# A change to a kernel

A Trainium2 kernel in raw Bass. Each change is traced through the code before it is run; then its result is given, and at the end why.

## The inputs

From the reference program:

~~~python
kernel_name = 'mk_xattn_ffn_d4_seqx_r8_a8e6a6'
~~~

The reference program's inputs, by name, type and shape:

~~~text
x: float32 [4, 512, 128]
ctx_1024: float32 [4, 77, 128]
mask_1xSxS2_ff0: float32 [1, 512, 77]
mask_BxSxS2_bk0: bool [4, 512, 77]
L0_xattn_fm_w: float32 [8, 8]
L0_xattn_fm_b: float32 [8]
L0_xattn_fc_w: float32 [128, 256]
L0_xattn_fc_b: float32 [128]
L0_ffn_Wg: float32 [128, 8]
L0_ffn_Ws1: float32 [128, 256]
L0_ffn_Ws3: float32 [128, 256]
L0_ffn_Ws2: float32 [256, 128]
L0_ffn_We1: float32 [8, 128, 256]
L0_ffn_We3: float32 [8, 128, 256]
L0_ffn_We2: float32 [8, 256, 128]
L1_xattn_Wq: float32 [128, 128]
L1_xattn_bq: float32 [128]
L1_xattn_Wk: float32 [128, 128]
L1_xattn_bk: float32 [128]
L1_xattn_Wv: float32 [128, 128]
L1_xattn_bv: float32 [128]
L1_xattn_Wo: float32 [128, 128]
L1_xattn_bo: float32 [128]
L1_ffn_gate_w: float32 [8, 128]
L1_ffn_gate_b: float32 [8]
L1_ffn_w1: float32 [8, 128, 512]
L1_ffn_b1: float32 [8, 512]
L1_ffn_w2: float32 [8, 512, 128]
L1_ffn_b2: float32 [8, 128]
L2_xattn_kernel_q: float32 [1, 1, 128, 128]
L2_xattn_kernel_k: float32 [1, 1, 128, 128]
L2_xattn_kernel_v: float32 [1, 1, 128, 128]
L2_xattn_bias_q: float32 [128]
L2_xattn_bias_k: float32 [128]
L2_xattn_bias_v: float32 [128]
L2_ffn_W1: float32 [512, 128]
L2_ffn_b1: float32 [512]
L2_ffn_W2: float32 [128, 512]
L2_ffn_b2: float32 [128]
L2_ffn_scale: float32 []
L3_xattn_Wq: float32 [128, 128]
L3_xattn_Wkv: float32 [128, 256]
L3_xattn_Wproj: float32 [128, 128]
L3_xattn_bproj: float32 [128]
L3_ffn_ln1_g: float32 [128]
L3_ffn_ln1_b: float32 [128]
L3_ffn_ln2_g: float32 [128]
L3_ffn_ln2_b: float32 [128]
L3_ffn_wq: float32 [128, 128]
L3_ffn_bq: float32 [128]
L3_ffn_wk: float32 [128, 128]
L3_ffn_bk: float32 [128]
L3_ffn_wv: float32 [128, 128]
L3_ffn_bv: float32 [128]
L3_ffn_wo: float32 [128, 128]
L3_ffn_bo: float32 [128]
L3_ffn_gate_w: float32 [128, 8]
L3_ffn_gate_b: float32 [8]
L3_ffn_w1: float32 [8, 128, 512]
L3_ffn_b1: float32 [8, 512]
L3_ffn_w2: float32 [8, 512, 128]
L3_ffn_b2: float32 [8, 128]
~~~

## The kernel

This version passes the check below. Parts that the changes do not touch are left out, as marked.

~~~python
from contextlib import ExitStack
from itertools import islice
import numpy as np
import concourse.bass as bass
from concourse import mybir
F32 = mybir.dt.float32
F32R = mybir.dt.float32r
BF16 = mybir.dt.bfloat16
U8 = mybir.dt.uint8
I32 = mybir.dt.int32
ALU = mybir.AluOpType
ACT = mybir.ActivationFunctionType
AX = mybir.AxisListType.X
NB, S, D, NK, NH = 4, 512, 128, 77, 16
NKP = NK + 1
CK = NB * NKP
# ... lines 17 to 21 left out
NT0 = 23
# ... lines 23 to 36 left out
    def at(self, *key):
        return self.sem, self.place[key] if Signal.sure else 0
    def all(self):
        return self.sem, self.total
# ... lines 41 to 45 left out
    def wait_ge(self, sem, value):
        if value and self.met.get(sem.name, 0) < value:
            self.met[sem.name] = value
            self.e.wait_ge(sem, value)
# ... lines 50 to 62 left out
        self.order, self.ends, self.paired = list(self.places), {}, False
    def only(self, places, paired=False):
        self.order, self.paired = list(places), paired
# ... lines 66 to 82 left out
        self.order = [x for x in self.order if x & 6 != k] + [k, k + 1]
# ... lines 84 to 93 left out
    at, live = [0] * len(streams), set(range(len(streams)))
# ... lines 95 to 115 left out
def program(nc, A, out):
    with ExitStack() as ctx:
        def sb(name, cols, dt=F32):
            return ctx.enter_context(nc.sbuf_tensor(name, [128, cols], dt))
        signals = []
        def signal(name, by=1):
            signals.append(Signal(ctx.enter_context(nc.semaphore(name)), by))
            return signals[-1]
        def mm(e, o, l, r, first=True, last=True):
            return e.matmul(o, l, r, start=first, stop=last, skip_group_check=True)
# ... lines 126 to 132 stand in the diff
        KB = sb("KB", 3 * 2048, F32R)
        RB = sb("RB", 8192)
# ... lines 135 to 137 left out
        STG = sb("STG", 2 * 512, F32R)
        KN = sb("KN", 2 * 512, F32R)
# ... lines 140 to 143 left out
        PT = sb("PT", 10 * 512 + 8)
# ... lines 145 to 147 left out
        CT = sb("CT", CK)
# ... lines 149 to 163 left out
        negI = sb("negI", 4 * NK + 4, BF16)
# ... lines 165 to 174 left out
        d3 = [nc.dram_tensor(f"d3{g}", (128 * NT[g], ROW), F32, kind="Internal").ap() for g in range(2)]
        d0 = [nc.dram_tensor(f"d0{g}", (128 * NT0, 128), F32, kind="Internal").ap() for g in range(2)]
# ... lines 177 to 182 stand in the diff
        slot = [PT[:, 512 * i:512 * i + 512] for i in range(10)]
        QN = [[STG[:, 0:512], STG[:, 512:1024]], [QB[:, 3072:3584], QB[:, 3584:4096]]]
        KNv = [[KN[:, 0:512], KN[:, 512:1024]], [KB[:, 3072:3584], KB[:, 3584:4096]]]
        QS = [QB[:, 512 * n:512 * n + 512] for n in range(3)]
        KS = [[KB[:, 1024 * n + 512 * m:1024 * n + 512 * m + 512] for m in range(2)] for n in range(3)]
        MXs = [KB[:, 4096 + 16 * n:4112 + 16 * n] for n in range(2)]
        MTs = [KB[:, 4608 + 128 * n:4736 + 128 * n] for n in range(2)]
        exps = [PT[:, 1024 * n:1024 * n + 1024] for n in range(4)] + [mkb[:, :].bitcast(F32), CX[:, 1536:2560], CX[:, 8960:9984]]
        PLANES = [((0, 2), (1,)), ((0, 1), (2,))]
# ... lines 192 to 197 stand in the diff
        W13 = RA[:, 0:9 * 512].rearrange("p (e n) -> p e n", e=9)
        W2m = RA[:, 9 * 512:9 * 512 + 9 * 256].rearrange("p (e c n) -> p e c n", e=9, c=2)
        w1e = RB[:, 0:4096].rearrange("p (e n) -> p e n", e=8)
        w2e = RB[:, 4096:8192].rearrange("p (e c n) -> p e c n", e=8, c=4)
        w1g = RA[:, 0:4096].rearrange("p (e n) -> p e n", e=8)
        w2g = RA[:, 4096:8192].rearrange("p (e c n) -> p e c n", e=8, c=4)
        wvp = S2[:, 0:256]
        wv0 = S0[:, 768:1024]
        bv0 = OC[0:NK, 0:256]
# ... lines 207 to 211 left out
        KP = RB[:, 0:CK]
# ... lines 213 to 286 left out
        units = [(kind, b) for kind in ("l0x", "l0f", "l1x", "l2x", "l2f", "l3x") for b in range(NB)]
        att = {"l0x": a0, "l1x": a1, "l3x": a3}
        rows = {"l0x": 0, "l1x": 1, "l2f": 2, "l3x": 3}
        def queries_at(i):
            return CX[:, 2048 * (i % 2):2048 * (i % 2) + 1024].rearrange("p (c n) -> p c n", c=2)
        def outputs_at(key, r):
# ... lines 293 to 297 left out
            return CX[:, 1024 + 2048 * (r // 2) + 512 * (r % 2):1536 + 2048 * (r // 2) + 512 * (r % 2)]
        ld = {n: signal("ld_" + n, 16) for n in
              ("l0", "l0b", "ctx", "c", "x0", "x1", "x2", "x3", "c2", "rb", "cb", "l0f", "l1", "l2", "zero", "zero3",
               "l1f", "l2w", "l3x", "l3f", "l1b", "l3s", "zc", "l2m", "c3", "c0", "zero0")}
# ... lines 302 to 307 stand in the diff
        exr = signal("exr", 16)
        eo = [signal(f"eo{i}", 16) for i in range(R1)]
        xl = [signal(f"xl{b}", 16) for b in range(NB)]
        lq = [signal("lq0", 16), signal("lq1", 16)]
        w1in = [signal(f"w1{i}", 16) for i in range(3)]
        q3in = [signal(f"s3{b}", 16) for b in range(NB)]
        q3x = [signal(f"f3{i}", 16) for i in range(4)]
        q0in = [signal(f"s0{b}", 16) for b in range(NB)]
        q0x = [signal("f00", 16), signal("f01", 16)]
        q0o = [[signal(f"o0{g}{i}", 16) for i in range(2)] for g in range(2)]
        q0g = [signal(f"g0{b}", 16) for b in range(NB)]
        fin = [signal("fin0", 16), signal("fin1", 16)]
        turned, projected, raw, mxT = signal("turned"), signal("projected"), signal("raw"), signal("mxT")
        scored, weighed, finT, finN, outp = signal("scored"), signal("weighed"), signal("finT"), signal("finN"), signal("outp")
        kproj, vproj, logit, up0, down0 = signal("kproj"), signal("vproj"), signal("logit"), signal("up0"), signal("down0")
        capT, capU, capD, pe2 = signal("capT"), signal("capU"), signal("capD"), signal("pe2")
        e3, e0 = signal("e3"), signal("e0")
        hT, qact, kact, kcA, expd, xone = signal("hT"), signal("qact"), signal("kact"), signal("kcA"), signal("expd"), signal("xone")
# ... lines 326 to 329 left out
        rmax, mtc, vprep, otc, den_, onorm, resid = (signal("rmax"), signal("mtc"), signal("vprep"), signal("otc"), signal("den"),
                                                     signal("onorm"), signal("resid"))
# ... lines 332 to 337 stand in the diff
        eslots = Banks(range(len(exps)))
        def x_at(i):
            kind, b = units[i]
            if kind == "l0x":
# ... lines 342 to 347 left out
        def h_free(i):
# ... lines 349 to 351 left out
            kind, b = units[j]
# ... lines 353 to 374 left out
        before = {2: 0, 3: 1, 8: 2, 9: 3, 10: 8, 11: 9, 20: 10, 21: 11, 22: 20, 23: 21}
# ... lines 376 to 398 left out
        def tensor(e, w):
# ... lines 400 to 412 left out
            def norm(i):
                return none()
            def prepare(a):
                w.wait_ge(*ld[a.ready].all())
                w.wait_ge(*ld["ctx"].all())
                if a.expo:
                    w.wait_ge(*init.at("blk"))
                for c in range(a.nq):
                    k, free = banks.take(kact, a.n0, c)
                    w.wait_ge(*free)
                    mm(e, PS[:, k, 0:CK], a.wk[:, c, :], CT[:, :]).then_inc(*kproj(a.n0, c))
                    banks.hold(k)
                    yield
                    banks.free(k)
                yield
                n = NH * a.vd
                if a.expo:
                    w.wait_ge(*init.at("wvp"))
                for b in range(NB):
                    k, free = banks.take(vprep, a.ready, b)
                    w.wait_ge(*free)
                    mm(e, PS[0:NK, k, 0:n], CT[:, NKP * b:NKP * b + NK], a.wv).then_inc(*vproj(a.ready, b))
                    banks.hold(k)
                    yield
                    banks.free(k)
            def front(i):
# ... lines 439 to 447 left out
            def ahead(i):
                kind, b = units[i]
                a = att[kind]
                w.wait_ge(*banks.take_at(1, hT, i))
                w.wait_ge(*normed.at(i))
                w.wait_ge(*ld["c"].all())
                for t in range(4):
                    m = e.transpose(PS[:, 1, 128 * t:128 * t + 128], Hv[i % 2][:, 128 * t:128 * t + 128], ident[:, :])
                m.then_inc(*turned(i))
                yield
                for c in range(a.nq):
                    w.wait_ge(*banks.take_at(1 - c, qact, i, c))
                    w.wait_ge(*hT.at(i))
                    w.wait_ge(*ld[a.ready].all())
                    mm(e, PS[:, 1 - c, :], a.wq[:, c, :], HTv[i % 2]).then_inc(*projected(i, c))
                    yield
            def cross_front(i):
                kind, b = units[i]
                a, Q = att[kind], queries_at(i)
                rn = 4 // a.nq
                w.wait_ge(*kcA.at(a.n0, a.nq - 1))
                w.wait_ge(*kcD.at(a.n0, a.nq - 1))
                w.wait_ge(*qact.at(i, a.nq - 1))
# ... lines 471 to 497 left out
            def values(i, r):
                a, b = att[units[i][0]], units[i][1]
                w.wait_ge(*banks.take_at(0, otc, i, r))
                w.wait_ge(*vprep.at(a.ready, 3))
                if a.expo:
                    w.wait_ge(*vact.at(3))
                w.wait_ge(*expd.at(i, r, 3))
                for j in range(4):
                    m = mm(e, PS[32 * j:32 * j + 32, 0, :], vall[0:NK, b, 4 * r + j, :], slot[aslots.of(weighed, i, r, j)][0:NK, :])
# ... lines 507 to 509 left out
            def cross_back(i):
                kind, b = units[i]
                a, Q = att[kind], queries_at(i)
# ... lines 513 to 521 stand in the diff
                            m.then_inc(*scored(i, r, j))
                    if a.mask:
                        for j in range(4):
                            m = mm(e, PS[0:NK, 4 + j, :], negI[0:NK, 0:NK], mkb[0:NK, 512 * b:512 * b + 512], False, True)
                            m.then_inc(*scored(i, r, j))
# ... lines 527 to 588 left out
            def shared(b):
# ... lines 590 to 605 left out
                m.then_inc(*down0(i))
# ... lines 607 to 609 left out
            def place0(g):
# ... lines 611 to 613 left out
                mm(e, PS[:, k, 0:8], ones[:, :], P0[g][:, 64:72]).then_inc(*e0("count", g))
# ... lines 615 to 619 left out
            def experts0():
                reg = {}
                def turn0(q):
# ... lines 623 to 628 left out
                    m.then_inc(*e0("x", q))
# ... lines 630 to 632 left out
                def up(i):
# ... lines 634 to 637 left out
                    w.wait_ge(*route_.at("p0", i // NT0, "te"))
                    c = 24 * (i // NT0) + i % NT0
                    reg[i] = e.value_load(ints3[0:1, c:c + 1], min_val=0, max_val=7)
                    mm(e, PS[:, k, :], xts0[q % 2][:, 128 * t:128 * t + 128], RA[:, bass.ds(reg[i] * 512, 512)]).then_inc(*e0("u", i))
                    yield
                def middle(i):
# ... lines 644 to 648 left out
                    m.then_inc(*e0("m", i))
                    yield
                def down(i):
# ... lines 652 to 659 left out
                    m.then_inc(*e0("d", i))
# ... lines 661 to 664 left out
            def route(b):
# ... lines 666 to 689 left out
            def capacity():
# ... lines 691 to 725 left out
            def l2_prepare():
# ... lines 727 to 729 left out
                mm(e, PS[:, k, 0:CK], S2v[:, 128:256], CT[:, :]).then_inc(*pe2("k"))
# ... lines 731 to 742 left out
            def l2x_back(i):
# ... lines 744 to 748 left out
                mm(e, PS[0:NK, k, :], KP[:, NKP * b:NKP * b + NK], QP[:, 512 * (i % 2):512 * (i % 2) + 512]).then_inc(*pe2(i, "s"))
# ... lines 750 to 830 left out
            def first(s):
                yield
            def second(s):
                Q, K = QS[s % 3], KS[s % 3]
                w.wait_ge(*placed[s % 3].at("s", s))
# ... lines 836 to 844 left out
            def maxima(s):
# ... lines 846 to 850 left out
            def third(s):
                Q, K = QS[s % 3], KS[s % 3]
                w.wait_ge(*mq[s % 2].at("s", s))
                for c in range(4):
                    for p2 in range(2):
# ... lines 856 to 860 left out
                        m.then_inc(*scored("s", s, c, p2))
# ... lines 862 to 880 left out
            def tail4(b):
# ... lines 882 to 941 left out
            def experts3():
                w.wait_ge(*ld["l3f"].all())
# ... lines 944 to 976 left out
            def hook(name, places=()):
                if name == "banks":
                    banks.only(places)
                elif name == "self":
                    banks.only(range(7), True)
                elif name == "experts3":
                    banks.only(range(8))
            order(norm, ahead, front, back, tail, prepare, route, capacity, l2_prepare, self_norms, first, second, maxima, third, fourth, tail4,
                  route3, place3, experts3, gate, shared, place0, experts0, gather0, hook)
        def scalar(e, w):
# ... lines 987 to 992 left out
            def norm(i):
                return none()
            def prepare(a):
                for c in range(a.nq):
                    yield
                    P = PS[:, banks.of(kact, a.n0, c), 0:CK].rearrange("p (b k) -> p b k", b=4)
                    w.wait_ge(*kproj.at(a.n0, c))
# ... lines 1000 to 1005 stand in the diff
                    elif a.bk is None:
                        e.activation(EK[c], P, ACT.Copy).then_inc(*kact(a.n0, c))
                    else:
                        w.wait_ge(*ld["cb"].all())
                        e.activation(EK[c], P, ACT.Identity, bias=a.bk, scale=1.0).then_inc(*kact(a.n0, c))
                    w.wait_ge(*kact.at(a.n0, c))
                    w.wait_ge(*ld["c"].all())
                    if a.n0 == 2:
                        w.wait_ge(*scored.at(3, 3, 3))
                    for r in range(1, 4 // a.nq, 2):
                        r += c * 4 // a.nq
                        m = e.activation(a.km[:, :, r, :], EK[c][:, :, 0:NK], ACT.Copy, scale=a.rows[r])
                    m.then_inc(*kcA(a.n0, c))
                yield
                for b in range(NB):
                    yield
                    if a.expo:
                        n = NH * a.vd
                        w.wait_ge(*vprep.at(a.ready, b))
                        E = slot[8 + b % 2]
                        e.activation(vall[0:NK, b, :, 0:a.vd], E[0:NK, 0:n].rearrange("p (h c) -> p h c", c=a.vd), ACT.Exp).then_inc(*vact(b))
            def front(i):
# ... lines 1028 to 1040 left out
            def ahead(i):
                kind, b = units[i]
                a, Q = att[kind], queries_at(i)
                w.wait_ge(*turned.at(i))
                w.wait_ge(*h_free(i))
                e.activation(HTv[i % 2], PS[:, 1, :], ACT.Copy).then_inc(*hT(i))
                yield
                for c in range(a.nq):
                    P = PS[:, 1 - c, :]
                    w.wait_ge(*projected.at(i, c))
                    w.wait_ge(*q_free((i,), 0))
                    if a.expo:
                        w.wait_ge(*init.at("bq"))
                        e.activation(Q[:, c, :], P, ACT.Exp, bias=a.bq, scale=1.0).then_inc(*qact(i, c))
                    elif a.bq is None:
                        e.activation(Q[:, c, :], P, ACT.Copy).then_inc(*qact(i, c))
                    else:
                        w.wait_ge(*ld["cb"].all())
                        e.activation(Q[:, c, :], P, ACT.Identity, bias=a.bq, scale=1.0).then_inc(*qact(i, c))
                    yield
# ... lines 1061 to 1093 left out
            def cross_back(i):
                a = att[units[i][0]]
                for r in range(4):
                    for j in range(4):
                        s, free = aslots.take(weighed, i, r, j)
                        w.wait_ge(*free)
                        w.wait_ge(*scored.at(i, r, j))
                        e.activation(slot[s][0:NK, :], PS[0:NK, 4 + j, :], ACT.Exp, bias=0.0, scale=a.scale).then_inc(*expd(i, r, j))
# ... lines 1102 to 1138 left out
            def experts0():
                def turn0(q):
                    yield
                    n = quads0[q][2]
                    w.wait_ge(*e0.at("x", q))
                    w.wait_ge(*(e0.at("u", tiles0.index((q - 1, 0)) - 1) if q >= 2 else (None, 0)))
                    e.activation(xts0[q % 2][:, 0:128 * n], PS[:, banks.of(a0e, "x", q), 0:128 * n], ACT.Copy).then_inc(*a0e("x", q))
                def up(i):
                    w.wait_ge(*e0.at("u", i))
                    w.wait_ge(*(e0.at("m", i - 3) if i >= 3 else finT.at(2, 3)))
                    e.activation(hid0[i % 3], PS[:, banks.of(d0e, "h", i), 0:256], ACT.Silu).then_inc(*a0e("s", i))
                    yield
                def middle(i):
                    if i % 2:
                        w.wait_ge(*e0.at("m", i))
                        w.wait_ge(*(e0.at("d", i - 3) if i >= 3 else finT.at(2, 3)))
                        e.activation(hidT0[i % 3], PS[:, banks.of(a0e, "m", i), 0:256], ACT.Copy).then_inc(*a0e("m", i))
                    yield
                def down(i):
# ... lines 1158 to 1160 left out
                    if t == n - 1 and q % 2 == 0:
                        w.wait_ge(*e0.at("d", i))
# ... lines 1163 to 1167 left out
            def route(b):
# ... lines 1169 to 1177 left out
            def capacity():
# ... lines 1179 to 1197 left out
            def l2_prepare():
# ... lines 1199 to 1201 left out
                e.activation(KP, PS[:, banks.of(act2, "k"), 0:CK], ACT.Relu, bias=cols[:, 11:12], scale=1.0).then_inc(*act2("k"))
                yield
            def self_norms(b):
# ... lines 1205 to 1208 left out
                e.activation(HTv[b % 2], PS[:, banks.of(hT, "s", b), :], ACT.Identity, bias=cols[:, 26:27],
                             scale=cols[:, 25:26]).then_inc(*hT("s", b))
# ... lines 1211 to 1217 stand in the diff
                        w.wait_ge(*zw[b - 2].all())
                    e.activation(N[0], PS[:, banks.of(qsplit, "n", b, n), :], ACT.Identity, bias=bias_, scale=1.0).then_inc(*qact("n", b, n))
                    yield
            def first(s):
# ... lines 1222 to 1224 left out
            def maxima(s):
                w.wait_ge(*mxT.at("s", s))
                w.wait_ge(*(mq[s % 2].at("s", s - 2) if s >= 2 else scored.at(23, 3, 3)))
                e.activation(MTs[s % 2][0:16, :], PS[0:16, banks.of(mts, "s", s), 0:128], ACT.Copy).then_inc(*mts("s", s))
                yield
            def third(s):
                for c in range(4):
                    for p2 in range(2):
                        p, free = eslots.take(weighed, "s", s, c, p2)
                        w.wait_ge(*free)
                        w.wait_ge(*scored.at("s", s, c, p2))
# ... lines 1236 to 1246 left out
            def tail4(b):
# ... lines 1248 to 1287 left out
        def vector(e, w):
# ... lines 1289 to 1311 left out
            def norm(i):
# ... lines 1313 to 1318 left out
            def prepare(a):
                for c in range(a.nq):
                    yield
                    w.wait_ge(*kact.at(a.n0, c))
                    w.wait_ge(*ld["c"].all())
                    if a.n0 == 2:
                        w.wait_ge(*scored.at(3, 3, 3))
                    for r in range(0, 4 // a.nq, 2):
                        r += c * 4 // a.nq
                        m = e.tensor_scalar(a.km[:, :, r, :], EK[c][:, :, 0:NK], a.rows[r], None, ALU.mult)
                    m.then_inc(*kcD(a.n0, c))
                yield
                vd, n = a.vd, NH * a.vd
                vz = VB[0:NK, 0:2048].rearrange("p (g c) -> p g c", c=32)
                if not a.expo:
                    w.wait_ge(*weighed.at(11 if a.mask else 3, 3))
                e.memset(vz[:, :, vd + 1:32], 0.0)
                e.memset(vz[:, :, vd:vd + 1], 1.0)
                for b in range(NB):
                    yield
                    w.wait_ge(*vproj.at(a.ready, b))
                    k = banks.of(vprep, a.ready, b)
                    src = PS[0:NK, k, 0:n].rearrange("p (h c) -> p h c", c=vd)
                    dst = vall[0:NK, b, :, 0:vd]
                    if a.expo:
                        if b >= 2:
                            w.wait_ge(*vact.at(b - 2))
                        w.wait_ge(*init.at("bv"))
                        m = e.tensor_tensor(slot[8 + b % 2][0:NK, 0:n], PS[0:NK, k, 0:n], a.bv, ALU.add)
                    elif a.bv is None:
                        m = e.tensor_copy(dst, src)
                    else:
                        w.wait_ge(*ld["rb"].all())
                        m = e.tensor_tensor(dst, src, a.bv.rearrange("p (h c) -> p h c", c=vd), ALU.add)
                    m.then_inc(*vprep(a.ready, b))
            def front(i):
# ... lines 1355 to 1376 left out
            def ahead(i):
                yield from idle(att[units[i][0]].nq + 1)
            def cross_front(i):
# ... lines 1380 to 1385 left out
                for t in range(4):
                    w.wait_ge(*raw.at(i, t))
                    o = M[:, t, :].rearrange("p (i c) -> p i c", i=4)[:, :, 0:4]
                    e.tensor_reduce(o, PS[:, 0:4, 0:308].rearrange("p i (r k) -> p i r k", k=NK), AX, ALU.max).then_inc(*rmax(i, t))
# ... lines 1390 to 1394 left out
                    e.tensor_scalar(m4, m4.bitcast(F32), 0.0, None, ALU.max).then_inc(*rmax(i, "all"))
# ... lines 1396 to 1399 left out
                if i in before:
                    w.wait_ge(*scored.at(before[i], 3, 3))
                e.tensor_copy(MTc[i % 2], PS[:, 3, :]).then_inc(*mtc(i))
                yield
            def back(i):
                kind, b = units[i]
                if kind == "l2x":
# ... lines 1407 to 1410 left out
                    e.tensor_tensor(P[0:NK, :], P[0:NK, :], mkf[0:NK, :], ALU.add).then_inc(*dve2(i, "s"))
# ... lines 1412 to 1534 left out
            def shared(b):
# ... lines 1536 to 1543 left out
                w.wait_ge(*down0.at(i))
                e.scalar_tensor_tensor(Xb[b], PS[:, banks.of(mixed, i), :], 1.0 / 3.0, Xb[b], ALU.mult, ALU.add).then_inc(*mixed(i))
            def place0(g):
# ... lines 1547 to 1552 left out
                w.wait_ge(*e0.at("count", g))
# ... lines 1554 to 1580 left out
                e.tensor_tensor(v8(T), base.rearrange("p (o e) -> p o e", o=1).broadcast_to((128, NT0, 8)), v8(c_tile), ALU.is_le).then_inc(*route_(*key, 9))
# ... lines 1582 to 1586 left out
                e.tensor_copy(ints3[:, 24 * g:24 * g + NT0], te).then_inc(*route_(*key, "te"))
                yield
                yield from idle(8)
            def experts0():
# ... lines 1591 to 1597 left out
                def middle(i):
                    if i % 2 == 0:
                        w.wait_ge(*e0.at("m", i))
                        w.wait_ge(*(e0.at("d", i - 3) if i >= 3 else finT.at(2, 3)))
                        e.tensor_copy(hidT0[i % 3], PS[:, banks.of(d0e, "m", i), 0:256]).then_inc(*d0e("m", i))
                    yield
                def down(i):
# ... lines 1605 to 1607 left out
                    if t == n - 1 and q % 2:
                        w.wait_ge(*e0.at("d", i))
# ... lines 1610 to 1625 left out
            def route(b):
# ... lines 1627 to 1648 left out
                e.tensor_tensor(E, L, over8(R[:, 80:84]), ALU.subtract).then_inc(*route_(*key, 7))
# ... lines 1650 to 1683 left out
            def capacity():
# ... lines 1685 to 1721 left out
            def l2_prepare():
# ... lines 1723 to 1729 left out
                e.tensor_scalar(VP[0:NK, :], VP[0:NK, :], 0.0, None, ALU.max).then_inc(*dve2("v"))
                yield
            def self_norms(b):
# ... lines 1733 to 1746 left out
                for n, (N, bias_) in enumerate(((QN[b % 2], a4.bq), (KNv[b % 2], a4.bk))):
                    w.wait_ge(*qact.at("n", b, n))
                    e.scalar_tensor_tensor(N[1], PS[:, banks.of(qsplit, "n", b, n), :], bias_, N[0].bitcast(F32),
                                           ALU.add, ALU.subtract).then_inc(*qsplit("n", b, n))
                    yield
            def first(s):
                yield
            def second(s):
                w.wait_ge(*(mxT.at("s", s - 2) if s >= 2 else scored.at(23, 3, 3)))
# ... lines 1756 to 1762 left out
            def maxima(s):
# ... lines 1764 to 1768 left out
            def tail4(b):
# ... lines 1770 to 1802 left out
            def place3(g):
# ... lines 1804 to 1854 left out
                Q = PT[:, 4096:4096 + 32 * n]
# ... lines 1856 to 1861 left out
                e.tensor_reduce(BS[g], Q.rearrange("p (i e) -> p i e", e=8), AX, ALU.add).then_inc(*route_(*key, "bias"))
# ... lines 1863 to 1893 left out
            def hook(name, *a):
                if name == "masks":
                    w.wait_ge(*ld["l2"].all())
                    e.tensor_copy(mkb[0:NK, :], mk8[0:NK, :])
                    i3 = ident[0:NK, 0:NK].rearrange("p (o k) -> p o k", o=1).broadcast_to((NK, 4, NK))
                    e.tensor_scalar(negI[0:NK, 0:4 * NK].rearrange("p (h k) -> p h k", h=4), i3, -BIG, None, ALU.mult).then_inc(*masks("l3x"))
                elif name == "l3x1":
                    w.wait_ge(*pe2.at(19, "down"))
                    for v in V4:
                        vz = v.rearrange("p (g c) -> p g c", c=32)
                        e.memset(vz[:, :, 9:32], 0.0)
                        m = e.memset(vz[:, :, 8:9], 1.0)
                    m.then_inc(*init("v4"))
                elif name == "self":
                    w.wait_ge(*vproj.at("l3x", 3))
                    e.memset(P3[0][:, 0:8], 0.0)
                    e.memset(P3[1][:, 0:8], 0.0).then_inc(*init("p3"))
# ... lines 1911 to 1924 left out
            e.tensor_tensor(bv0, bv0, OC[0:NK, 256:512], ALU.mult).then_inc(*init("bv"))
# ... lines 1926 to 1931 left out
            order(norm, ahead, front, back, tail, prepare, route, capacity, l2_prepare, self_norms, first, second, maxima, third, fourth, tail4,
                  route3, place3, experts3, gate, shared, place0, experts0, gather0, hook)
        def gpsimd(e, w):
# ... lines 1935 to 1946 left out
            def norm(i):
                kind, b = units[i]
# ... lines 1949 to 1954 stand in the diff
                w.wait_ge(*resid.at(8 + b))
                w.wait_ge(*(sc1[b - 2].all() if b >= 2 else (None, 0)))
# ... lines 1957 to 1965 left out
            def capacity():
                def down(x):
# ... lines 1968 to 1970 left out
                    for n, (_, c) in enumerate(CP):
                        w.wait_ge(*capV.at("r", x, n))
                        e.indirect_dma_start(x1, bass.IndirectOffsetOnAxis(ap=raws1i[x % R1][0:c, ROW1 * n + 257:ROW1 * n + 258], axis=0),
                                             raws1[x % R1][0:c, n, 128:256], None, bounds_check=NB * S - 1, oob_is_err=False).then_inc(*eo[x % R1](x, n))
# ... lines 1975 to 1984 left out
            def tail4(b):
# ... lines 1986 to 2003 left out
            def experts3():
                def down(i):
# ... lines 2006 to 2008 left out
                    e.indirect_dma_start(out3, bass.IndirectOffsetOnAxis(ap=ints[:, 4 * q + t:4 * q + t + 1], axis=0),
                                         slot[6 + q % 2][:, 128 * t:128 * t + 128], None, bounds_check=NB * S - 1, oob_is_err=False).then_inc(*fin[q % 2](q, t))
                yield from steps3(lambda i: idle(1), lambda q: idle(1), down)
            def place0(g):
# ... lines 2013 to 2015 left out
                for b in (2 * g, 2 * g + 1):
                    w.wait_ge(*route_.at("p0", g, "slot", b))
                    w.wait_ge(*normed.at(4 + b))
                    for t in range(4):
                        w.wait_ge(*(e0.at("u", 9 + 4 * (4 * (b % 2) + t) // 3) if g else (None, 0)))
                        for n in range(2):
                            c = 8 * b + 4 * n + t
                            e.indirect_dma_start(d0[g], bass.IndirectOffsetOnAxis(ap=ints[:, c:c + 1], axis=0),
                                                 H0[b][:, 128 * t:128 * t + 128], None, bounds_check=128 * NT0 - 1, oob_is_err=False).then_inc(*q0in[b](t, n))
                        yield
            def gather0(b):
                for q in q0o[b // 2]:
                    w.wait_ge(*q.all())
                for t in range(4):
                    for n in range(2):
                        c = 8 * b + 4 * n + t
                        e.indirect_dma_start(G0[b][n][:, 128 * t:128 * t + 128], None, o0[b // 2],
                                             bass.IndirectOffsetOnAxis(ap=ints[:, c:c + 1], axis=0),
                                             bounds_check=128 * NT0 - 1, oob_is_err=False).then_inc(*q0g[b](t, n))
                    yield
                yield
            def hook(name, *a):
                if name == "self":
                    w.wait_ge(*scored.at(23, 3, 3))
                    for n in range(3):
                        e.memset(KB[:, 1024 * n:1024 * n + 1024].bitcast(F32), 0.0).then_inc(*pinit("ks", n))
            nothing = lambda *a: none()
# ... lines 2043 to 2049 stand in the diff
                e.dma_start(dst, src).then_inc(*ld[name]())
            def front(i):
                kind, b = units[i]
                if kind not in att:
                    yield from idle(2)
                if kind == "l2f":
                    lt = LT[64 * (i % 2):64 * (i % 2) + 1, 0:2048]
                    w.wait_ge(*normed.at(i))
                    w.wait_ge(*(pe2.at(i - 2, "w2") if i >= 18 else capD.at(7)))
                    e.dma_start(lt.rearrange("o (t d) -> o t d", t=16), Hv[i % 2][1:17, 0:128]).then_inc(*lq[i % 2](i))
# ... lines 2060 to 2065 stand in the diff
                    Z = zqk[n][b].rearrange("(a r) c -> a r c", r=32)
                    for lo in range(2):
                        w.wait_ge(*(qsplit if lo else qact).at("n", b, n))
                        for p in PLANES[n][lo]:
                            e.dma_start(Z[:, 8 * p:8 * p + 8, :], N[lo].bitcast(F32)).then_inc(*zw[b](n, p))
            def first(s):
                b, g = s // 4, s % 4
                w.wait_ge(*zw[b].all())
                w.wait_ge(*ld["zc"].all())
                w.wait_ge(*qs_free(s))
                e.dma_start(QS[s % 3].bitcast(F32), zqk[0][b][128 * g:128 * g + 128, :]).then_inc(*placed[s % 3]("s", s))
                w.wait_ge(*ks_free(s))
                w.wait_ge(*pinit.at("ks", s % 3))
# ... lines 2079 to 2084 stand in the diff
                for j in range(4):
                    e.dma_start(QS[s % 3][32 * j + 24:32 * j + 25, :].rearrange("o (t q) -> o t q", t=4).bitcast(F32),
                                MTs[s % 2][4 * j:4 * j + 4, :].bitcast(F32)).then_inc(*mq[s % 2]("s", s))
                yield
            def route(b):
# ... lines 2090 to 2093 left out
            def capacity():
# ... lines 2095 to 2118 left out
            def experts3():
# ... lines 2120 to 2126 left out
                def weights(i):
                    w.wait_ge(*ld["l3f"].all())
# ... lines 2129 to 2131 left out
                    e.dma_start(w13[i % 3], RA[:, bass.ds(reg * 512, 512)]).then_inc(*w1in[i % 3](i))
# ... lines 2133 to 2150 left out
            def experts0():
                def fetch(q):
# ... lines 2153 to 2155 left out
                    w.wait_ge(*(e0.at("x", q - 2) if q >= 2 else (None, 0)))
# ... lines 2157 to 2172 left out
                yield from steps0(lambda i: idle(1), turn0, lambda i: idle(1), down)
            def hook(name, *a):
# ... lines 2175 to 2180 stand in the diff
                    w.wait_ge(*e0.at("d", 2 * NT0 - 1))
                    load("l1f", w1e, A["l1_w1"].rearrange("e p n -> p e n"))
                    w.wait_ge(*route_.at("p0", 1, "te"))
                    load("l3x", w3[:, 0:512], A["l3x_w"])
# ... lines 2185 to 2194 stand in the diff
                elif name == "capacity":
                    for q in eo:
                        w.wait_ge(*q.all())
                    for b in range(NB):
                        e.dma_start(Xb[b].rearrange("p (t d) -> p t d", t=4), x1[S * b:S * b + S, :].rearrange("(t p) d -> p t d", p=128)).then_inc(*xl[b](b))
                    load("l3s", w4[:, 0:512], A["l3s_w"])
# ... lines 2201 to 2206 stand in the diff
                    for b in range(NB):
                        for n in range(2):
                            load("zc", zqk[n][b].rearrange("(a r) c -> a r c", r=32)[:, 24:32, :], A["c_z"][n])
            nothing = lambda *a: none()
            x_in = lambda b: load(f"x{b}", Xb[b].rearrange("p (t d) -> p t d", t=4), A["x"][b].rearrange("(t p) d -> p t d", p=128))
            load("l0", S0[:, 760:1280], A["l0_pack"])
            load("l0b", cols[:, 0:2], A["fm_b"])
            load("ctx", CT[:, :], A["ctxT"])
            load("c", msk[:, :], A["c_mask"])
            x_in(0)
            load("c", ident[:, :], A["c_ident"])
            load("l0b", OC[0:NK, 0:512], A["fm_br"])
            for b in range(1, NB):
                x_in(b)
            load("c2", tri[:, :], A["c_tri"])
# ... lines 2222 to 2227 left out
            load("l0f", W2m, A["l0_w2"].rearrange("e (c p) n -> p e c n", p=128))
            load("l1", S1[:, 0:512], A["l1_w"])
            load("l2", mk8[0:NK, :], A["mbT"])
            load("l2", b1t[:, :], A["b1"])
            load("l2", b2t[0:8, :], A["b2"])
            load("c2", off1[:, :], A["c_off"])
            load("c0", C0, A["c_0"])
            w.wait_ge(*init.at("ot"))
            for i in range(2):
                z = d0[i].rearrange("(p t) d -> p (t d)", p=128)
                load("zero0", z[:, 0:2048], OT[:, 0:2048])
                load("zero0", z[:, 2048:128 * NT0], OT[:, 0:128 * NT0 - 2048])
            w.wait_ge(*ld["zero0"].all())
            for i in range(2):
                z, z0 = d3[i].rearrange("(p t) d -> p (t d)", p=128), d0[i].rearrange("(p t) d -> p (t d)", p=128)
                for a in range(0, ROW * NT[i], 128 * NT0):
# ... lines 2244 to 2250 stand in the diff
        def p3_free(step, i):
            return e3.at(step, i - 3) if i >= 3 else weighed.at("s", 15, 3)
        def x3_free(q):
            return e3.at("u", tiles3.index((q - 2, quads3[q - 2][2] - 1))) if q >= 2 else weighed.at("s", 11, 3)
        def raw3_free(q):
            if q >= 4:
                return resid.at("o", q - 4)
            return (weighed.at("s", 11, 3), weighed.at("s", 11, 3), scored.at("s", 15, 3, 1), scored.at("s", 15, 3, 1))[q]
# ... lines 2259 to 2262 left out
        def steps0(up, turn0, middle, down):
            yield from turn0(0)
            for i in range(2 * NT0 + 2):
# ... lines 2266 to 2290 left out
        def order(norm, ahead, front, back, tail, prepare, route, capacity, l2_prepare, self_norms, first, second, maxima, third, fourth, tail4,
# ... lines 2292 to 2297 left out
            def run(i, *more, norm_at=(0.1, 0.3, 0.32, 0.5, 0.55), ahead_at=(0.62, 0.82, 0.89)):
                if i in RING:
                    hook("banks", RING[i])
                first = i in (0, 8, 12, 20)
# ... lines 2302 to 2328 left out
            hook("banks", [1])
            weave((back(3), [0.06, 0.31, 0.38, 0.56, 0.63, 0.81, 0.88]), (tail(2), [0.12] + [0.4 + 0.07 * n for n in range(8)]),
                  (norm(5), [0.01, 0.06, 0.07, 0.2, 0.25]), (gate(0), gate_at(0.03, 0.9)), (gate(1), gate_at(0.51, 0.85)))
            hook("l0f0")
            hook("banks", [1, 4, 5, 6, 7])
            weave((place0(0), [0.0, 0.02, 0.06, 0.1, 0.12, 0.13, 0.2, 0.27, 0.34, 0.41, 0.48, 0.52, 0.54]),
                  (tail(3), [0.04 + 0.05 * n for n in range(9)]), (norm(6), [0.03, 0.06, 0.065, 0.18, 0.2]), (gate(2), gate_at(0.35)),
                  (shared(0), [0.05, 0.12, 0.22]), (shared(1), [0.28, 0.38, 0.6]), (norm(7), [0.52, 0.55, 0.56, 0.75, 0.78]))
            tiles = experts0()
            part = lambda a, b: (islice(tiles, place_at(b) - place_at(a) if b < 2 * NT0 else None), place_at(b) - place_at(a))
            hook("banks", range(6))
            weave(part(0, 23), (gate(3), gate_at(0.02, 0.3)), (shared(2), [0.25, 0.28, 0.36]), (shared(3), [0.6, 0.65, 0.75]),
                  (place0(1), [0.22, 0.24, 0.26, 0.28, 0.3] + [0.31 + 0.05 * n for n in range(8)]))
# ... lines 2342 to 2348 stand in the diff
            routes = [route(b) for b in range(3)]
            route_end = [0.04, 0.05, 0.08, 0.13, 0.14, 0.16, 0.205, 0.21, 0.22, 0.23]
            run(10, (islice(routes[0], 10), [0.51, 0.56, 0.61, 0.66, 0.71, 0.865, 0.9, 0.92, 0.94, 0.96]))
            run(11, (routes[0], route_end), (islice(routes[1], 10), [0.51, 0.56, 0.61, 0.66, 0.71, 0.82, 0.87, 0.9, 0.93, 0.96]))
            weave((back(11), [0.06, 0.31, 0.38, 0.56, 0.63, 0.81, 0.88]), (tail(10), [0.05 * n for n in range(9)]), (routes[1], route_end),
                  (routes[2], 20, 0.47), (tail(11), [0.92 + 0.02 * n for n in range(9)]), (route(3), 20, 1.05))
            hook("banks", range(8))
            hook("l1x")
            hook("masks")
            weave((prepare(a3), 6))
            weave((capacity(), 1))
            hook("capacity")
            hook("l2m")
            weave((l2_prepare(), 6))
            weave((norm(12), 6))
# ... lines 2364 to 2527 left out
~~~

## The check

Each version is built for the chip and then run in the instruction-level simulator with its race detector on. The run must end, and the outputs must be finite and agree with the reference within bounds. A version can fail by a data race, a semaphore race, a deadlock, NaN or inf, wrong values, a read of memory that it has not written, or a refusal by the build. The simulator fills memory that was never written with NaN and refuses most reads of bytes that still belong to an earlier tile.

## Change 1, to the kernel above

~~~diff
--- before.py
+++ after.py
@@ -126,7 +126,9 @@
         PS = ctx.enter_context(nc.psum_tensor("PS", [128, 8, 512], F32))
         X = sb("X", NB * 512)
         Xb = [X[:, 512 * b:512 * b + 512] for b in range(NB)]
-        RA = sb("RA", 8192)
+        with nc.sbuf_tensor("RA", [128, 8192], F32) as RAt:
+            RA = RAt
+        RR = sb("RR", 8192, F32R)
         with nc.sbuf_tensor("CX", [128, 10240], F32) as CXt:
             CX = CXt
         QB = sb("QB", 2 * 2048, F32R)
@@ -177,6 +179,8 @@
         o0 = [nc.dram_tensor(f"o0{g}", (128 * NT0, 128), F32, kind="Internal").ap() for g in range(2)]
         dbuf = nc.dram_tensor("dbuf", (8 * CAP, ROW1), F32, kind="Internal").ap()
         zqk = [[nc.dram_tensor(f"z{n}{b}", (512, 512), F32, kind="Internal").ap() for b in range(NB)] for n in "qk"]
+        zq1 = [nc.dram_tensor(f"zq1{n}", (16, 24, 512), F32, kind="Internal").ap() for n in range(2)]
+        zk1 = [nc.dram_tensor(f"zk1{n}", (16, 24, CK), F32, kind="Internal").ap() for n in range(2)]
         x1 = nc.dram_tensor("x1", (NB * S, 128), F32, kind="Internal").ap()
         Hv = [Ht[:, 0:512], Ht[:, 512:1024], None]
         HTv = [HT[:, 0:512], HT[:, 512:1024]]
@@ -192,6 +196,10 @@
         KM = [CX[:, 4096 + 1232 * n:4096 + 1232 * n + 1232].rearrange("p (b r k) -> p b r k", b=4, r=4) for n in range(2)]
         MTc = [KB[:, 2464 + 512 * n:2976 + 512 * n] for n in range(2)]
         MXc = [KB[:, 3488 + 512 * n:4000 + 512 * n].rearrange("p (t c) -> p t c", t=4) for n in range(2)]
+        QP1 = [RR[:, 2048 * n:2048 * n + 2048] for n in range(2)]
+        KP1 = RR[:, 6912:8192]
+        QHL = [STG[:, 0:512], STG[:, 512:1024]]
+        KHL = [KN[:, 0:CK], KN[:, 512:512 + CK]]
         SEL = KB[:, 4512:5024].rearrange("p (r k) -> p r k", r=4)
         EK = [CX[:, 9120 + CK * n:9120 + CK * n + CK].rearrange("p (b k) -> p b k", b=4) for n in range(2)]
         vall = VB[:, 0:2048].rearrange("p (b h c) -> p b h c", b=4, h=16)
@@ -302,6 +310,9 @@
         mq = [signal("mq0", 16), signal("mq1", 16)]
         zw = [signal(f"zw{b}", 16) for b in range(NB)]
         placed = [signal(f"placed{n}", 16) for n in range(3)]
+        qw1 = [signal("qw10", 16), signal("qw11", 16)]
+        qr1 = [signal("qr10", 16), signal("qr11", 16)]
+        kw1, kr1 = zw[2], placed[2]
         sc1 = [signal(f"sc1{b}", 16) for b in range(NB)]
         xw = [signal(f"xw{b}", 16) for b in range(NB)]
         ex = [signal(f"ex{i}", 16) for i in range(R1)]
@@ -332,6 +343,7 @@
         route_, glu, mixed, capV, dve2, d3e, masks = (signal("route"), signal("glu"), signal("mixed"), signal("capV"), signal("dve2"),
                                                              signal("d3e"), signal("masks"))
         d0e, comb = signal("d0e"), signal("comb")
+        split = signal("split")
         pinit, rstd, xrow = signal("pinit"), signal("rstd"), signal("xrow")
         banks = Banks(range(8))
         aslots = Banks(range(8))
@@ -513,9 +525,16 @@
                 w.wait_ge(*mtc.at(i))
                 w.wait_ge(*init.at("sel"))
                 for r in range(4):
+                    if not a.expo:
+                        w.wait_ge(*kr1.at(a.n0, 3))
+                        w.wait_ge(*qr1[i % 2].at(i, 3))
                     for j in range(4):
                         w.wait_ge(*banks.take_at(4 + j, expd, i, r, j))
-                        mm(e, PS[0:NK, 4 + j, :], a.km[32 * j:32 * j + 32, b, r, :], Q[32 * j:32 * j + 32, r * a.nq // 4, :], True, False)
+                        if a.expo:
+                            mm(e, PS[0:NK, 4 + j, :], a.km[32 * j:32 * j + 32, b, r, :], Q[32 * j:32 * j + 32, r * a.nq // 4, :], True, False)
+                        else:
+                            mm(e, PS[0:NK, 4 + j, :], KP1[32 * j:32 * j + 24, CK * r + NKP * b:CK * r + NKP * b + NK],
+                               QP1[i % 2][32 * j:32 * j + 24, 512 * r:512 * r + 512], True, False)
                     for j in range(4):
                         m = mm(e, PS[0:NK, 4 + j, :], SEL[32 * j:32 * j + 32, r, 0:NK], MTc[i % 2][32 * j:32 * j + 32, :], False, not a.mask)
                         if not a.mask:
@@ -1000,6 +1019,8 @@
                     if a.n0:
                         w.wait_ge(*kcA.at(a.n0 - 1, 0))
                         w.wait_ge(*kcD.at(a.n0 - 1, 0))
+                    if a.n0 == 2:
+                        w.wait_ge(*split.at("klo", 1))
                     if a.expo:
                         w.wait_ge(*init.at("bq"))
                         e.activation(EK[c], P, ACT.Exp, bias=a.bk, scale=1.0).then_inc(*kact(a.n0, c))
@@ -1211,7 +1232,9 @@
                 yield from idle(2)
                 for n, (N, bias_) in enumerate(((QN[b % 2], a4.bq), (KNv[b % 2], a4.bk))):
                     w.wait_ge(*projected.at("n", b, n))
-                    if b == 1:
+                    if b == 0:
+                        w.wait_ge(*(kw1.at(2, 2) if n else qw1[1].at(23, 2)))
+                    elif b == 1:
                         w.wait_ge(*finT.at(23, 3))
                         w.wait_ge(*scored.at(23, 3, 3))
                     elif b >= 2:
@@ -1949,6 +1972,29 @@
                 yield from layernorm(i % 2, (i,))
                 if kind in rows:
                     add_row(Xb[b], rows[kind], (i,))
+            def ahead(i):
+                kind, b = units[i]
+                yield
+                yield
+                if att[kind].expo:
+                    return
+                Q = queries_at(i)[:, 0, :]
+                w.wait_ge(*qact.at(i, 0))
+                w.wait_ge(*(qw1[(i - 1) % 2].at(i - 1 if i != 20 else 11, 2) if i > 8 else (None, 0)))
+                e.tensor_copy(QHL[0], Q).then_inc(*split("qhi", i))
+                w.wait_ge(*split.at("qhi", i))
+                e.tensor_tensor(QHL[1], Q, QHL[0].bitcast(F32), ALU.subtract).then_inc(*split("qlo", i))
+            def prepare(a):
+                if a.expo:
+                    return
+                yield
+                yield
+                w.wait_ge(*kact.at(a.n0, 0))
+                w.wait_ge(*(kw1.at(1, 2) if a.n0 == 2 else (None, 0)))
+                e.tensor_copy(KHL[0], CX[:, 9120:9120 + CK]).then_inc(*split("khi", a.n0))
+                w.wait_ge(*split.at("khi", a.n0))
+                e.tensor_tensor(KHL[1], CX[:, 9120:9120 + CK], KHL[0].bitcast(F32), ALU.subtract).then_inc(*split("klo", a.n0))
+                yield
             def route(b):
                 yield from layernorm(2, ("r", b))
                 r = row1[b % 2]
@@ -2043,7 +2089,7 @@
             e.memset(nh[:, :], -0.5).then_inc(*pinit("half"))
             e.memset(ones[:, :], 1.0).then_inc(*pinit("ones"))
             e.memset(prev[:, 0:8], 0.0).then_inc(*pinit("prev"))
-            order(norm, nothing, nothing, nothing, nothing, nothing, route, capacity, nothing, self_norms, nothing, nothing, nothing, nothing, nothing, tail4,
+            order(norm, ahead, nothing, nothing, nothing, prepare, route, capacity, nothing, self_norms, nothing, nothing, nothing, nothing, nothing, tail4,
                   route3, place3, experts3, nothing, nothing, place0, nothing, gather0, hook)
         def sync(e, w):
             def load(name, dst, src):
@@ -2060,6 +2106,41 @@
                     yield from idle(4)
                 elif kind == "l2x":
                     yield
+                elif kind != "l0x":
+                    if i > 8:
+                        queries(i)
+                    yield
+            def queries(i):
+                w.wait_ge(*qw1[i % 2].at(i, 2))
+                w.wait_ge(*(scored.at(before[i], 3, 3) if before[i] >= 8 else e0.at("d", 2 * NT0 - 1)))
+                w.wait_ge(*down0.at(7))
+                for j in range(4):
+                    e.dma_start(QP1[i % 2][32 * j:32 * j + 24, :].rearrange("p (r c) -> p r c", r=4).bitcast(F32),
+                                zq1[i % 2][4 * j:4 * j + 4, :, :].rearrange("r p c -> p r c")).then_inc(*qr1[i % 2](i, j))
+            def ahead(i):
+                yield
+                yield
+                if units[i][0] == "l0x":
+                    return
+                z = zq1[i % 2]
+                w.wait_ge(*(qr1[i % 2].at(before[i], 3) if before[i] >= 8 else (None, 0)))
+                w.wait_ge(*split.at("qhi", i))
+                e.dma_start(z[:, 0:8, :], QHL[0].bitcast(F32)).then_inc(*qw1[i % 2](i, 0))
+                e.dma_start(z[:, 16:24, :], QHL[0].bitcast(F32)).then_inc(*qw1[i % 2](i, 1))
+                w.wait_ge(*split.at("qlo", i))
+                e.dma_start(z[:, 8:16, :], QHL[1].bitcast(F32)).then_inc(*qw1[i % 2](i, 2))
+            def keys(n):
+                z = zk1[n - 1]
+                w.wait_ge(*split.at("khi", n))
+                e.dma_start(z[:, 0:8, :], KHL[0].bitcast(F32)).then_inc(*kw1(n, 0))
+                e.dma_start(z[:, 8:16, :], KHL[0].bitcast(F32)).then_inc(*kw1(n, 1))
+                w.wait_ge(*split.at("klo", n))
+                e.dma_start(z[:, 16:24, :], KHL[1].bitcast(F32)).then_inc(*kw1(n, 2))
+                w.wait_ge(*kw1.at(n, 2))
+                w.wait_ge(*(scored.at(11, 3, 3) if n == 2 else (None, 0)))
+                for j in range(4):
+                    e.dma_start(KP1[32 * j:32 * j + 24, 0:4 * CK].rearrange("p (r c) -> p r c", r=4).bitcast(F32),
+                                z[4 * j:4 * j + 4, :, :].rearrange("r p c -> p r c")).then_inc(*kr1(n, j))
             def self_norms(b):
                 yield from idle(13)
                 for n, N in enumerate((QN[b % 2], KNv[b % 2])):
@@ -2079,6 +2160,11 @@
                 for j in range(4):
                     e.dma_start(KS[s % 3][j % 2][32 * j:32 * j + 32, :].bitcast(F32),
                                 zqk[1][b][128 * g + 32 * j:128 * g + 32 * j + 32, :]).then_inc(*placed[s % 3]("s", s))
+                w.wait_ge(*scored.at(23, 3, 3))
+                if s < 8:
+                    load("l3f", w1g[:, s, :], A["l3_w1"][s])
+                else:
+                    load("l3f", w2g[:, s - 8, :, :], A["l3_w2"][s - 8].rearrange("(c p) n -> p c n", p=128))
                 yield
             def maxima(s):
                 w.wait_ge(*mts.at("s", s))
@@ -2175,6 +2261,10 @@
                 if name == "l0f0":
                     w.wait_ge(*vproj.at("l0", 3))
                     load("l2w", S2[:, :], A["l2_w"])
+                elif name == "l1k":
+                    keys(1)
+                elif name == "l1q":
+                    queries(8)
                 elif name == "l1x0":
                     for q in q0in:
                         w.wait_ge(*q.all())
@@ -2185,10 +2275,6 @@
                     for b in range(NB):
                         w.wait_ge(*comb.at(b))
                     load("l1f", w2e, A["l1_w2"].rearrange("e (c p) n -> p e c n", p=128))
-                    for b in range(NB):
-                        w.wait_ge(*down0.at(4 + b))
-                    load("l3f", w1g, A["l3_w1"].rearrange("e p n -> p e n"))
-                    load("l3f", w2g, A["l3_w2"].rearrange("e (c p) n -> p e c n", p=128))
                 elif name == "l1x":
                     w.wait_ge(*outp.at(11))
                     load("l1b", b2r, A["l1_b2r"])
@@ -2201,6 +2287,7 @@
                 elif name == "l2m":
                     w.wait_ge(*capD.at(7))
                     load("l2m", mkf[0:NK, :], A["mfT"])
+                    keys(2)
                 elif name == "l3x1":
                     w.wait_ge(*dve2.at(19, "w2"))
                     load("c3", C3[:, 0:128], A["c_3"])
@@ -2244,7 +2331,7 @@
                     n = min(128 * NT0, ROW * NT[i] - a)
                     load("zero3", z[:, a:a + n], z0[:, 0:n])
             load("zero", dbuf.rearrange("(p t) d -> p (t d)", p=128), A["c_fill"])
-            order(nothing, nothing, front, nothing, nothing, nothing, route, capacity, nothing, self_norms, first, nothing, maxima, nothing, nothing,
+            order(nothing, ahead, front, nothing, nothing, nothing, route, capacity, nothing, self_norms, first, nothing, maxima, nothing, nothing,
                   nothing, nothing, nothing, experts3, nothing, nothing, nothing, experts0, nothing, hook)
             for q in fin:
                 w.wait_ge(*q.all())
@@ -2342,7 +2429,9 @@
             second_rows = gather0(1)
             weave(part(23, 36), (gather0(0), [0.2, 0.25, 0.3, 0.35, 0.8]), (prepare(a1), 6),
                   (islice(second_rows, 4), [0.45, 0.5, 0.55, 0.9]), (norm(8), [0.81, 0.84, 0.85, 0.97, 0.98]))
+            hook("l1k")
             run(8, part(36, 46), (second_rows, [0.28, 0.3]), norm_at=(0.32, 0.37, 0.38, 0.56, 0.6))
+            hook("l1q")
             run(9, (gather0(2), [0.01, 0.02, 0.03, 0.04, 0.76]), (gather0(3), [0.06, 0.07, 0.86, 0.87, 0.99]),
                 norm_at=(0.77, 0.78, 0.8, 0.89, 0.9), ahead_at=(0.96, 0.98))
             hook("l1x0")
~~~

### Trace

1. Hunks in order.
- `RA` becomes a scoped tensor, and `RR` (8192 F32R) is allocated after it.
- DRAM `zq1[2]` (16,24,512) and `zk1[2]` (16,24,CK) are added.
- Views are added: `QP1` = RR 0:2048 and 2048:4096, `KP1` = RR 6912:8192, `QHL` on STG, `KHL` on KN.
- Signals `qw1`, `qr1`, `split` are added; `kw1` is `zw[2]`, `kr1` is `placed[2]`.
- Tensor `cross_back` takes `KP1`/`QP1` where `a.expo` is false.
- Scalar `prepare` waits `split("klo",1)` when n0=2; scalar `self_norms` b=0 gets waits.
- GpSimd gets `ahead` and `prepare`; sync gets `queries`, `ahead`, `keys`.
- The `l3f` loads move from hook `l1x0` into sync `first(s)`.
- Hook `l2m` gains `keys(2)`; both `order` calls change; hooks `l1k` and `l1q` surround `run(8)`.

2. Allocation. RA is 8192*4 = 32768 bytes and is released before RR, also 32768 bytes, is taken. Total space does not grow. `CX` uses the same form, and its 10240 columns equal `QB` 4096 plus `KB` 6144. So RA and RR share bytes, and every RR write has to be ordered against RA users of the same bytes.

3. RA map in layer 0: `W13` is 0:4608 and `W2m` is 4608:4608+9*256 = 6912. KP1 begins at 6912 and needs 4*312 = 1248 of 1280 columns. Does `keys(1)`, issued before `run(8, part(36, 46), ...)`, hit a live weight? The dynamic read `RA[:, bass.ds(reg[i] * 512, 512)]` has reg at most 7, so it ends at column 4096. W2m ends at 6912. The byte ranges are disjoint.
Whether a detector would widen a register-addressed read to all of RA is not decided here; by actual addresses there is no overlap.

4. QP1 covers 0:4096, which overlaps expert weights 0 to 7. `queries(8)` waits `e0.at("d", 2 * NT0 - 1)` and `down0.at(7)`. The Trainium skill's TensorE page states that matmuls start and complete in program order, so completion of the last down covers all earlier ups. `queries(9)` has before[9]=3 and takes the same wait. `queries(10)` waits scored(8,3,3), the last reader of QP1[0]; 20 waits scored 10, and 22 waits scored 20. Each closes.

5. Shapes and head order. `zq1[:, 0:8, :]` takes 128 rows as 16 groups of 8, like the self-attention writes. For j, `z[4*j:4*j+4]` rearranged is [24,4,512], matching QP1 rows 32j:32j+24 with r in the columns. Block (j,r) therefore holds rows 32j+8r to 32j+8r+7. The masks `a.rows` are in lines left out; the value index `4 * r + j` shows a permuted head order, but the matmul keeps the same PSUM bank for each j, so this is correct if row mask r picks the r-th group of eight. `a.scale` is applied in the Exp.
Planes: q is (hi, lo, hi) and k is (hi, hi, lo), giving hi·hi + lo·hi + hi·lo. Only lo·lo is lost.

6. Operands. `KP1[32j:32j+24, ...]` and `QP1` both start at partition 32j and are F32R. The key offset 312r+78b is even. Output is 77 partitions in bank 4+j, one bank per row tile, and 512 columns fill one bank. The following SEL matmul has first=False in the same bank. Each bank is taken before its first matmul. GpSimd touches only SBUF. Legal.

7. Split writers. GpSimd `ahead(8)` waits qact(8,0), writes QHL[0], waits `split("qhi", 8)`, then writes QHL[1]. At i=9 it waits qw1[0].at(8,2) = 48, meaning all three DMAs of i=8 landed. At i=20 it waits qw1[1].at(11,2). No other use of STG before `self_norms` is printed.
Can Q in CX be overwritten under GpSimd? `q_free` is left out; if it tests scored(before[i]), scored(i) needs qr1(i,3), then qw1(i,2), then split qlo(i), a complete chain.

8. Semaphore counts. qw1[0] reads 48 after i=8 and 96 after i=10. The increments for 10 follow `split("qhi", 10)`, which follows GpSimd's wait on qw1[1] of 9; sync has already waited qw1[0] at 48 for `queries(8)`. qr1[0] is 64 after i=8; increments for 10 come only after scored(8,3,3), so after the tensor wait.
kw1: keys(1) gives 48, keys(2) gives 96. GpSimd waits 48 before producing khi(2), and sync issues keys(2) after khi(2). Self-attention increments to `zw[2]` begin at b=2, after sync waited 96 and after scalar waited 96 at b=0. kr1: 64, then 128 after scored(11,3,3); `placed[2]("s",2)` comes after layer 3's cross attention. No wait can be met by a wrong increment. Three writes sharing one semaphore are awaited only at their full sum.

9. Key source. GpSimd reads `CX[:, 9120:9120+CK]`, which is EK[0]. The next writer is scalar `prepare(a3)`, now behind `split.at("klo", 1)`. The later overlap, exps CX 8960:9984, follows scored(23), which follows kr1(2,3) and thus klo(2). KHL reuse for n=2 waits kw1.at(1,2). Closed.

10. DRAM. zq1[0] is rewritten for i=10 after qr1[0].at(8,3), so its four reads have finished. zk1 has one buffer per n. `keys` waits kw1(n,2) before reading, and `queries` waits qw1(i,2). Every one of the 24 rows is written.

11. Does a third segment get lost when `ahead_at=(0.96, 0.98)` has two places? GpSimd and sync yield twice, then work. Vector `prepare` with nq=1 yields six times under `weave((prepare(a3), 6))` and still has the b=3 copy after the sixth yield, on which `vprep.at(a.ready, 3)` depends. So weave drains a generator past its places.

12. Deadlock. `keys(1)` waits klo(1); kact(1,0) is issued in the weave before it, and sync's fetches for that weave are already issued. `queries(8)` sits in hook `l1q`, after `part(36, 46)` with the final sync fetches; in `front(8)` it would have blocked them, and `if i > 8` avoids that. `queries(i)` needs sync's own `ahead(i)` to be issued earlier; front already needs qact(i), but the body of `run` is left out. Likewise the position of `self_norms(0)` against ahead(23), for `qw1[1].at(23, 2)`, is left out. No cycle is shown.
Argument positions: `order(norm, ahead, ..., prepare, ...)` places GpSimd's functions second and sixth; sync's ahead is second. Right.

13. Moved loads. s=0..7 fill w1g[s], s=8..15 fill w2g[s-8] as [128,4,128]. All wait scored(23,3,3), the last read of QP1 and KP1. Sixteen loads are counted by `ld["l3f"].all()`, awaited by `experts3`. The comb wait stays before the second `l1f` load; the dropped down0 waits protected RA and are replaced by down0(7) in `queries` and by scored(23). KP1 never touches W2m.

14. Self-attention reuse. QN[0] is STG and KNv[0] is KN. At b=0 scalar waits qw1[1].at(23,2) for n=0 and kw1.at(2,2) for n=1; vector writes the low halves only after qact. Closed.

15. Forecast. The riskiest new access is the QP1 and KP1 write over RA bytes while layer 0 ends; `e0.at("d", 2 * NT0 - 1)` and the column bound 6912 close it. What remains lies in left-out lines: other users of STG, the order inside `run`, and the semaphore total. No printed line leads to a failure, so a pass is forecast.

Verdict before the run: it passes the check (chance of passing: 77 in 100).

### Result

The version deadlocked.

~~~text
DeadlockException: Deadlock detected!
simulate(): machine quiescent with 56 timeline(s) still parked — deadlock:
  core 0 I-1459: parked on SemWait { wait: SyncWait { sync_type: semaphore, id: 131, ant_name: Some("zw2"), wait_mode: sem_ge_imm, wait_value: Some(192), wait_reg: None }, receive_overhead_ns: 35 }
  core 0 I-232: parked on SemWait { wait: SyncWait { sync_type: semaphore, id: 155, ant_name: Some("eo0"), wait_mode: sem_ge_imm, wait_value: Some(48), wait_reg: None }, receive_overhead_ns: 0 }
  core 0 I-2501: parked on SemWait { wait: SyncWait { sync_type: semaphore, id: 210, ant_name: Some("capD"), wait_mode: sem_ge_imm, wait_value: Some(5), wait_reg: None }, receive_overhead_ns: 4 }
  core 0 I-4659: parked on SemWait { wait: SyncWait { sync_type: semaphore, id: 208, ant_name: Some("capT"), wait_mode: sem_ge_imm, wait_value: Some(7), wait_reg: None }, receive_overhead_ns: 7 }
[cut]
~~~

## Trying a fix

The cut message shows a wait for `zw2` to reach 192, with `eo0` at 48, `capD` at 5 and `capT` at 7 unmet. `kw1` is `zw[2]`. `keys` counts 3 * 2 * 16 = 96 on it, and `self_norms(2)` adds six writes for another 96, so only the last of those stands at 192. Both writers use the key `(1, 2)`: `kw1(n, 2)` in `keys(1)` and `zw[b](n, p)` for the last key plane. The later place likely overwrites 48. GpSimd's `kw1.at(1, 2)` in `prepare(a3)` then waits for self-attention, and its capacity scatters behind it never issue; the other waits follow. The line `kw1, kr1 = zw[2], placed[2]` set this off. Step 8 counted 48 without the keys. The repair must give `keys` distinct places while keeping the shared semaphore and its total. `kr1` keys cannot meet `("s", s)`.

~~~diff
--- before.py
+++ after.py
@@ -1234,5 +1234,5 @@
                     w.wait_ge(*projected.at("n", b, n))
                     if b == 0:
-                        w.wait_ge(*(kw1.at(2, 2) if n else qw1[1].at(23, 2)))
+                        w.wait_ge(*(kw1.at("k", 2, 2) if n else qw1[1].at(23, 2)))
                     elif b == 1:
                         w.wait_ge(*finT.at(23, 3))
@@ -1991,5 +1991,5 @@
                 yield
                 w.wait_ge(*kact.at(a.n0, 0))
-                w.wait_ge(*(kw1.at(1, 2) if a.n0 == 2 else (None, 0)))
+                w.wait_ge(*(kw1.at("k", 1, 2) if a.n0 == 2 else (None, 0)))
                 e.tensor_copy(KHL[0], CX[:, 9120:9120 + CK]).then_inc(*split("khi", a.n0))
                 w.wait_ge(*split.at("khi", a.n0))
@@ -2133,9 +2133,9 @@
                 z = zk1[n - 1]
                 w.wait_ge(*split.at("khi", n))
-                e.dma_start(z[:, 0:8, :], KHL[0].bitcast(F32)).then_inc(*kw1(n, 0))
-                e.dma_start(z[:, 8:16, :], KHL[0].bitcast(F32)).then_inc(*kw1(n, 1))
+                e.dma_start(z[:, 0:8, :], KHL[0].bitcast(F32)).then_inc(*kw1("k", n, 0))
+                e.dma_start(z[:, 8:16, :], KHL[0].bitcast(F32)).then_inc(*kw1("k", n, 1))
                 w.wait_ge(*split.at("klo", n))
-                e.dma_start(z[:, 16:24, :], KHL[1].bitcast(F32)).then_inc(*kw1(n, 2))
-                w.wait_ge(*kw1.at(n, 2))
+                e.dma_start(z[:, 16:24, :], KHL[1].bitcast(F32)).then_inc(*kw1("k", n, 2))
+                w.wait_ge(*kw1.at("k", n, 2))
                 w.wait_ge(*(scored.at(11, 3, 3) if n == 2 else (None, 0)))
                 for j in range(4):
~~~

With three-part keys, the two `keys` waits stand at 48 and 96, and `zw[2].all()` stays 192. GpSimd's wait is met by `keys(1)` alone, so `capacity` can proceed. No semaphore or memory is added. The remaining risk is a fault that the deadlock hid after layer 1: the second key split, the layer 3 exchange, or the moved `l3f` loads. Their printed waits look complete, so a pass is the likelier outcome. Chance of passing: 80 in 100.

The patched version passed the check.

The pass confirms that the shared key was the fault, and nothing behind it failed the check; the patched version was not run on a chip. Distinct keys cure it: GpSimd waits for the `keys(1)` writes instead of later self-attention writes. No order is added, and the patch gives up nothing of the change. That a later place overwrites an earlier one rested on left-out lines and was marked likely. Sync's own wait in `keys(1)` looks up the same key. Whether it too was built with 192 depends on those left-out lines, and the unmet waits of the capacity stage suggest that sync got past it. No printed place still needs mending.

## Why change 1 failed

A signal holds one place per key: `at` returns `self.place[key]`, so two events that share a tuple share a value. Before the change `zw[2]` had only the self-attention writers, with distinct `(n, p)` keys, and its printed wait was `zw[b].all()`, which looks up no key. A chip would hang too: the wait cannot be satisfied, which the Trainium skill's page on debugging hangs lists as a cause.

The trace in hindsight. Step 8 went wrong at "GpSimd waits 48 before producing khi(2)". It counted increments in time and never compared the tuples in `.then_inc(*zw[b](n, p))` with those of `kw1(n, 2)`. `kw1.at(2, 2)` does not clash, because n in `zw` is only 0 or 1.

Step 9's "KHL reuse for n=2 waits kw1.at(1,2). Closed." used the same false value: the reuse is ordered, but the wait can never be met.

Step 12 followed the sync queue's waits and missed the cycle through GpSimd, so its "No cycle is shown" was false. Step 15's "No printed line leads to a failure" was false too. So was step 8's claim that three writes sharing one semaphore "are awaited only at their full sum": GpSimd's wait for the three writes of `keys(1)` asked for 192, not their sum of 48.

To carry over. When a change aliases an existing keyed signal, compare the key tuples of old and new increments as well as the running counts; an equal tuple can make `at` return another event's value.
